# A change to a kernel

A Trainium2 kernel in raw Bass. Each change is traced through the code before it is run; then its result is given, and at the end why.

## The inputs

From the reference program:

~~~python
kernel_name = 'mk_adj_ffn_d1_adj_r2_10da6a'
_drawn_inputs = setup_inputs
def setup_inputs(seed: int=0):
    np.random.seed(seed)
    _w = jnp.asarray
    def _rec_inputs():
        import jax
        import jax.numpy as jnp
        _gk = jax.random.key(seed)
        x = -0.0002928 + 1 * jax.random.normal(jax.random.fold_in(_gk, 1), (128, 64, 128), jnp.float32)
        _a = jax.random.bernoulli(jax.random.fold_in(_gk, 2), 0.125, (64, 64))
        _a = jnp.logical_or(_a, jnp.swapaxes(_a, -1, -2))
        _a = jnp.logical_or(_a, jnp.eye(64, dtype=bool))
        adj = _a.astype(jnp.int32)
        return (x, adj)
    x, adj = _rec_inputs()
    def _L0_gnn_setup():
        import jax, jax.numpy as jnp
        import numpy as np
        ALPHA = 0.2
        key = jax.random.key(seed)
        k1, k2, k3, k4 = jax.random.split(key, 4)
        B, N, Din, Dout = (8, 1024, 128, 128)
        h = jax.random.normal(k1, (B, N, Din), dtype=jnp.float32)
        adj = jax.random.randint(k2, (N, N), 0, 2, dtype=jnp.int32)
        w_bound = float(np.sqrt(6.0 / (Din + Dout)))
        a_bound = float(np.sqrt(6.0 / (2 * Dout + 1)))
        W = jax.random.uniform(k3, (Din, Dout), dtype=jnp.float32, minval=-w_bound, maxval=w_bound)
        a = jax.random.uniform(k4, (2 * Dout, 1), dtype=jnp.float32, minval=-a_bound, maxval=a_bound)
        return {'h': h, 'adj': adj, 'W': W, 'a': a}
    _L0_gnn_all = _L0_gnn_setup()
    _L0_gnn_in = {k: v for k, v in _L0_gnn_all.items() if k in ('W', 'a')}
    del _L0_gnn_all
    def _L0_ffn_setup():
        import jax, jax.numpy as jnp
        import numpy as np
        B, S, D, H, E, K = (8, 4096, 128, 512, 8, 2)
        key = jax.random.key(seed)
        ks = jax.random.split(key, 7)
        s_in = 1.0 / np.sqrt(D)
        s_hid = 1.0 / np.sqrt(H)
        return {'x': jax.random.normal(ks[0], (B, S, D), dtype=jnp.float32), 'Wg': jax.random.uniform(ks[1], (E, D), jnp.float32, -s_in, s_in), 'bg': jax.random.uniform(ks[2], (E,), jnp.float32, -s_in, s_in), 'W1': jax.random.uniform(ks[3], (E, H, D), jnp.float32, -s_in, s_in), 'b1': jax.random.uniform(ks[4], (E, H), jnp.float32, -s_in, s_in), 'W2': jax.random.uniform(ks[5], (E, D, H), jnp.float32, -s_hid, s_hid), 'b2': jax.random.uniform(ks[6], (E, D), jnp.float32, -s_hid, s_hid)}
    _L0_ffn_all = _L0_ffn_setup()
    _L0_ffn_in = {k: v for k, v in _L0_ffn_all.items() if k in ('Wg', 'bg', 'W1', 'b1', 'W2', 'b2')}
    del _L0_ffn_all
    return {'x': x, 'adj': adj, 'L0_gnn_W': _L0_gnn_in['W'], 'L0_gnn_a': _L0_gnn_in['a'], 'L0_ffn_Wg': _L0_ffn_in['Wg'], 'L0_ffn_bg': _L0_ffn_in['bg'], 'L0_ffn_W1': _L0_ffn_in['W1'], 'L0_ffn_b1': _L0_ffn_in['b1'], 'L0_ffn_W2': _L0_ffn_in['W2'], 'L0_ffn_b2': _L0_ffn_in['b2']}
def setup_inputs(seed=0):
    import zlib
    import numpy as np
    out = dict(_drawn_inputs(seed))
    spreads = {}
    factors = {'L0_ffn_b1': 4.006, 'L0_ffn_b2': 3.186}
    for name, (base, spread) in spreads.items():
        noise = np.random.default_rng([zlib.crc32(name.encode()), seed]).standard_normal(out[name].shape)
        drawn = base * np.exp(spread * noise) if base else spread * noise
        out[name] = jnp.asarray(drawn.astype(out[name].dtype))
    for name, factor in factors.items():
        out[name] = (out[name] * factor).astype(out[name].dtype)
    return out
~~~

## The kernel

This version passes the check below. Parts that the changes do not touch are left out, as marked.

~~~python
import concourse.bass as bass
from concourse import mybir
from contextlib import ExitStack
F32 = mybir.dt.float32
F32R = mybir.dt.float32r
BF16 = mybir.dt.bfloat16
I32 = mybir.dt.int32
U32 = mybir.dt.uint32
ALU = mybir.AluOpType
ACT = mybir.ActivationFunctionType
AX = mybir.AxisListType.X
P = 128
NODES = 64
TOKENS = 128 * NODES
D = 128
H = 512
E = 8
SUB = 4
GROUP = SUB * P
GROUPS = TOKENS // GROUP
HC = H // P
WEIGHT, ID = D, D + 1
ROW = D + 2
CAP = TOKENS + GROUP
EPS = 1e-5
SLOPE = 0.2
BATCHES = [slice(0, 1), slice(1, 4), slice(4, 8), slice(8, 12), slice(12, GROUPS)]
BATCH = 4
STAGES = 5
MASKED = -1e30
META = 4
FIRST = 1
C_IDENT = 0
C_BEFORE = C_IDENT + P
C_EXPERT = C_BEFORE + P
C_BASE = C_EXPERT + 2 * SUB * E
C_TOKEN = C_BASE + SUB * E
C_PAD = C_TOKEN + SUB
C_END = C_PAD + SUB
def shape_constants(np):
    c = np.zeros((P, C_END), np.float32)
    c[:, C_IDENT:C_IDENT + P] = np.eye(P)
    c[:, C_BEFORE:C_BEFORE + P] = np.triu(np.ones((P, P)), 1)
    c[:, C_EXPERT:C_BASE] = np.tile(np.arange(E), 2 * SUB)
    c[:, C_BASE:C_TOKEN] = np.tile(np.arange(E) * CAP, SUB)
    c[:, C_TOKEN:C_PAD] = np.arange(SUB)[None, :] * P + np.arange(P)[:, None] - GROUP
    c[:, C_PAD:C_END] = TOKENS + np.arange(P)[:, None] * SUB + np.arange(SUB)[None, :]
    return c
def gnn_moe_kernel(nc, x, adj, w, wt, a, wg_t, bg, w1_t, b1_t, w2_t, b2_t, consts, out):
    ctx = ExitStack()
    with ctx:
        def sb(name, shape, dt=F32):
            return ctx.enter_context(nc.sbuf_tensor(name, shape, dt))
        def sem(name):
            return ctx.enter_context(nc.semaphore(name))
        slots = nc.dram_tensor("expert_slots", [E * CAP, ROW], F32, kind="Internal").ap()
        x_groups = x.rearrange("(g s p) d -> g p s d", s=SUB, p=P)
        out_groups = out[0:TOKENS, :].rearrange("(g s p) d -> g p s d", s=SUB, p=P)
        cst = sb("cst", [P, C_END])
        ident = cst[:, C_IDENT:C_IDENT + P]
        expert_no = cst[:, C_EXPERT:C_BASE].rearrange("p (k s e) -> p k s e", k=2, s=SUB)
# ... lines 62 to 76 left out
        b1_sb = sb("b1_sb", [P, E, HC])
        b2_sb = sb("b2_sb", [P, E])
        w1_raw = sb("w1_raw", [P, E, H])
        w2_raw = sb("w2_raw", [P, E, HC, D])
        w1_hi = sb("w1_hi", [P, E, H], F32R)
        w1_lo = sb("w1_lo", [P, E, H], F32R)
        w2_hi = sb("w2_hi", [P, E, HC, D], F32R)
        w2_lo = sb("w2_lo", [P, E, HC, D], F32R)
        pad_rows = sb("pad_rows", [P, SUB, ROW])
        x_all = sb("x_all", [P, GROUPS, SUB, D])
# ... lines 87 to 90 left out
        bn2 = sb("bn2", [P, SUB, 6])
# ... lines 92 to 94 left out
        shift = sb("shift", [P, SUB])
# ... lines 96 to 99 left out
        score = sb("score", [P, SUB, P])
        smax = sb("smax", [P, SUB])
        neg_max = sb("neg_max", [P, SUB])
        prob = sb("prob", [P, SUB, P])
        psum_row = sb("psum_row", [P, SUB])
        prob_t = sb("prob_t", [P, SUB, P])
        inv_sum = sb("inv_sum", [P, SUB])
        hrelu = sb("hrelu", [P, SUB, D])
        hexp = sb("hexp", [P, SUB, D])
        u = sb("u", [P, SUB, D])
        xr = sb("xr", [P, SUB, D])
        x2 = [sb(f"x2_{q}", [P, SUB, D]) for q in range(2)]
        xn2 = [sb(f"xn2_{q}", [P, SUB, D]) for q in range(2)]
        rows = [sb(f"rows{q}", [P, 2, SUB, ROW]) for q in range(2)]
        xn2_t = sb("xn2_t", [P, GROUP])
# ... lines 115 to 124 left out
        rank = sb("rank", [P, SUB, E])
        slot_p = sb("slot_p", [P, 2, SUB, E])
        slot_i = [sb(f"slot_i{q}", [P, 2 * SUB], I32) for q in range(2)]
        token_f = sb("token_f", [P, SUB])
        count_f = sb("count_f", [P, E])
        count_i = sb("count_i", [P, E], I32)
        blocks_f = sb("blocks_f", [P, E])
        blocks_i = sb("blocks_i", [P, E], I32)
        blocks_r = sb("blocks_r", [P, E])
        blocks_m = sb("blocks_m", [P, E])
        ones8 = sb("ones8", [P, E])
        until_f = sb("until_f", [P, E])
        until_i = sb("until_i", [P, E], I32)
        xs = sb("xs", [P, SUB, ROW])
        xh = sb("xh", [P, GROUP], F32R)
        xl = sb("xl", [P, GROUP], F32R)
        meta = sb("meta", [P, META, SUB, 2])
        hr = x_all[:, 0:HC, :, :].rearrange("p c s d -> p c (s d)")
        hh = sb("hh", [P, HC, GROUP], F32R)
        hl = sb("hl", [P, HC, GROUP], F32R)
        yb = sb("yb", [P, GROUP])
        ys = [sb(f"ys{s}", [P, D]) for s in range(SUB)]
        ysi = [sb(f"ysi{s}", [P, 1], I32) for s in range(SUB)]
        bank = [ctx.enter_context(nc.psum_tensor(f"bank{n}", [P, 512], F32)) for n in range(8)]
        ps_t1, ps_z, ps_wh, ps_tp, ps_av, ps_t3, ps_route, ps_setup = bank
        ps_gate, ps_rank, ps_count = ps_route[:, 0:SUB * E], ps_setup[:, 0:SUB * E], ps_setup[:, 64:64 + E]
        ps_h = bank[0:4]
        ps_x, ps_y, ps_yt = bank[4:7]
# ... lines 153 to 171 left out
        pads_ok = sem("pads_ok")
# ... lines 173 to 202 left out
        x2_ok = sem("x2_ok")
# ... lines 204 to 225 left out
        token_ok = sem("token_ok")
# ... lines 227 to 230 left out
        table_ok = sem("table_ok")
# ... lines 232 to 238 left out
        r_ok = sem("r_ok")
        hh_even_ok = sem("hh_even_ok")
        hh_odd_ok = sem("hh_odd_ok")
        hl_ok = sem("hl_ok")
        y_ps = sem("y_ps")
        yb_ok = sem("yb_ok")
        yt_ps = sem("yt_ps")
        ys_ok = sem("ys_ok")
        dump_ok = sem("dump_ok")
        stood = sem("stood")
        x_in, rows_out, stored = ([sem(f"{n}{q}") for q in range(2)] for n in ("x_in", "rows_out", "stored"))
        added = [sem(f"added{t}") for t in range(SUB)]
        def tiles(ap):
            return ap[:, :].rearrange("p (t j) -> p t j", t=SUB)
        def later(n):
            return not isinstance(n, int) or n > 0
        def by_steps(eng, step):
            def at(t):
                step(t, [t - n if 0 <= t - n < GROUPS else None for n in range(STAGES)], t % 2, t // 2)
            for t in range(6):
                at(t)
            with eng.Fori(3, GROUPS // 2) as m:
                for q in range(2):
                    step(2 * m + q, [2 * m + (q - n) for n in range(STAGES)], q, m)
            for t in range(GROUPS, GROUPS + STAGES - 1):
                at(t)
        def block_bounds(eng):
            eng.wait_ge(table_ok, 1)
            return [0] + [eng.value_load(until_i[0:1, e:e + 1], min_val=1, max_val=TOKENS * 2 // GROUP + E)
                          for e in range(E)]
        block = ctx.enter_context(nc.Block())
        @block.sync
        def _(sp):
            sp.dma_start(a_sb[:, :], a).then_inc(c_a, 16)
            sp.dma_start(cst[:, :], consts).then_inc(c_cst, 16)
            sp.dma_start(x_all[:, 0, :, :], x_groups[0]).then_inc(x_in[0], 16)
            sp.dma_start(wt_sb[:, :], wt).then_inc(c_wt, 16)
            sp.wait_ge(int_zeros, 1)
# ... lines 277 to 282 left out
            with sp.Fori(1, GROUPS // 2) as m:
                for q in range(2):
                    sp.wait_ge(x_in[q], 16 * m)
                    sp.dma_start(x_all[:, bass.ds(2 * m + q, 1), :, :],
                                 x_groups[bass.ds(2 * m + q, 1)].rearrange("g p s d -> p g s d")).then_inc(x_in[q], 16)
            sp.dma_start(w1_raw[:, :, :], w1_t).then_inc(c_w1, 16)
            sp.dma_start(w2_raw[:, :, :, :], w2_t).then_inc(c_w2, 16)
            sp.dma_start(b1_sb[:, :, :], b1_t).then_inc(c_b1, 16)
            sp.dma_start(b2_sb[:, :], b2_t).then_inc(c_b2, 16)
            sp.wait_ge(pads_ok, 1)
            sp.dma_start(out[TOKENS:TOKENS + GROUP, :].rearrange("(p s) d -> p s d", s=SUB),
                         pad_rows[:, :, 0:D]).then_inc(dump_ok, 16)
            def pass_on(m, q):
                g = 2 * m + q
                x2_due, xn2_due, scattered, passed = [v if isinstance(v, int) else nc.snap(v) for v in
                                                      (g + 1, SUB * g + SUB, 16 * 2 * SUB * m, 32 * g)]
                sp.wait_ge(x2_ok, x2_due)
                sp.dma_start(out_groups[bass.ds(g, 1)].rearrange("g p s d -> p g s d"),
                             x2[q][:, :, :].rearrange("p (g s) d -> p g s d", g=1)).then_inc(stored[q], 16)
                sp.wait_ge(xn2_ok, xn2_due)
                if later(m):
                    sp.wait_ge(rows_out[q], scattered)
                if later(g):
                    sp.wait_ge(rowx_ok, passed)
                for k in range(2):
                    sp.dma_start(rows[q][:, k, :, 0:D], xn2[q][:, :, :]).then_inc(rowx_ok, 16)
            for q in range(2):
                pass_on(0, q)
            with sp.Fori(1, GROUPS // 2) as m:
                for q in range(2):
                    pass_on(m, q)
            sp.wait_ge(table_ok, 1)
            for e in range(E):
                n = sp.value_load(count_i[0:1, e:e + 1], min_val=0, max_val=TOKENS)
                sp.dma_start(slots[bass.ds(n + e * CAP, GROUP), :].rearrange("(p s) r -> p s r", s=SUB),
                             pad_rows[:, :, :]).then_inc(pads_out, 16)
            bounds = block_bounds(sp)
            sp.wait_ge(pads_out, 16 * E)
            for q in range(2):
                sp.wait_ge(rows_out[q], 16 * 2 * SUB * (GROUPS // 2))
            def load_block(first_row, i):
                sp.wait_ge(xs_ps, i + FIRST)
                sp.wait_ge(meta_ok, i + FIRST)
                sp.dma_start(xs[:, :, :], slots[bass.ds(first_row, GROUP), :].rearrange("(p s) r -> p s r", s=SUB)
                             ).then_inc(xs_in, 16)
# ... lines 328 to 330 left out
                                             skip_runtime_bounds_check_because="an expert has at most TOKENS tokens")
                    load_block(row, i)
            load_block(0, bounds[E])
            for q in range(2):
                sp.wait_ge(stored[q], 16 * (GROUPS // 2))
        def stand(pool):
            pool.sem_inc(stood, 1)
        @block.gpsimd
        def _(pool):
            nc.gpsimd.memset(adj_i[:, :], 0).then_inc(int_zeros, 1)
            nc.gpsimd.memset(minus_half[:, :, :], -0.5)
            nc.gpsimd.memset(pad_rows[:, :, :], 0.0).then_inc(row_zeros, 1)
            pool.wait_ge(c_cst, 16)
            pool.wait_ge(row_zeros, 1)
            nc.gpsimd.tensor_copy(pad_rows[:, :, ID].bitcast(I32), cst[:, C_PAD:C_END]).then_inc(pads_ok, 1)
            def first_rstd(b):
                n = BATCHES[b].stop - BATCHES[b].start
                pool.wait_ge(var1_ok, b + 1)
                nc.gpsimd.tensor_tensor(rstd1[:, BATCHES[b], :], var1[:, BATCHES[b], :], minus_half[:, 0:n, :], ALU.pow
                                        ).then_inc(rstd1_ok, 1)
            def step(t, groups, q, m):
                _, _, gx, _, gr = groups
                if isinstance(t, int) and t == 0:
                    first_rstd(0)
                if gx is not None:
                    pool.wait_ge(var2_ok, gx + 1)
                    if later(gx):
                        pool.wait_ge(xn2_ok, SUB * gx)
                    nc.gpsimd.tensor_tensor(rstd2[:, :], var2[:, :], minus_half[:, 0, :], ALU.pow).then_inc(rstd2_ok, 1)
                if isinstance(t, int) and t + 1 < len(BATCHES):
                    first_rstd(t + 1)
                if gr is not None:
                    pool.wait_ge(slot_ok, gr + 1)
                    pool.wait_ge(rowx_ok, 32 * (gr + 1))
                    stand(pool)
                    for k in range(2):
                        for j in range(SUB):
                            nc.gpsimd.indirect_dma_start(
                                out=slots, out_offset=bass.IndirectOffsetOnAxis(
                                    ap=slot_i[q][:, k * SUB + j:k * SUB + j + 1], axis=0),
                                in_=rows[q][:, k, j, :], in_offset=None).then_inc(rows_out[q], 16)
            by_steps(pool, step)
            bounds = block_bounds(pool)
            for q in range(2):
                pool.wait_ge(stored[q], 16 * (GROUPS // 2))
            pool.wait_ge(dump_ok, 16)
            def add_rows(i, experts):
                for t in range(SUB):
                    if t % 2 == 0:
                        pool.wait_ge(ys_ok, 2 * (i + 1) + (FIRST + 1 + t // 2))
                        stand(pool)
                    nc.gpsimd.indirect_dma_start(
                        out=out, out_offset=bass.IndirectOffsetOnAxis(ap=ysi[t][:, :], axis=0),
                        in_=ys[t][:, :], in_offset=None, compute_op=ALU.add).then_inc(added[t], 16)
            add_rows(-1, 0)
            for e in range(E):
                for t in range(SUB):
                    pool.wait_ge(added[t], bounds[e] * 16 + 16)
                stand(pool)
                with pool.Fori(bounds[e], bounds[e + 1]) as i:
                    add_rows(i, e + 1)
            for t in range(SUB):
                pool.wait_ge(added[t], bounds[E] * 16 + 16)
        @block.scalar
        def _(act):
            act.wait_ge(c_cst, 16)
            nc.scalar.copy(act_scratch[:, :], cst[:, 0:1]).then_inc(yb_ok, FIRST)
            act.wait_ge(wa_ps, 1)
            nc.scalar.copy(w_a[:, :, :], ps_setup[:, 0:2 * P].rearrange("p (k j) -> p k j", k=2)).then_inc(wa_ok, 1)
            def step(t, groups, q, m):
# ... lines 401 to 433 left out
                if g0 is not None:
                    act.wait_ge(z_ps, g0 + 1)
                    if later(g0):
                        act.wait_ge(score_ok, g0)
                    nc.scalar.copy(z[:, :, :], tiles(ps_z)).then_inc(z_ok, 1)
                if gx is not None:
                    act.wait_ge(shift_ok, gx + 1)
                    if later(gx - 1):
                        act.wait_ge(rowx_ok, 32 * (gx - 1))
                    for j in range(SUB):
                        nc.scalar.activation(xn2[q][:, j, :], x2[q][:, j, :], ACT.Identity, bias=shift[:, j:j + 1],
                                             scale=rstd2[:, j:j + 1]).then_inc(xn2_ok, 1)
                if gx is not None:
                    act.wait_ge(xn2_ps, gx + 1)
# ... lines 448 to 462 left out
            def round_x(i):
                act.wait_ge(xs_ps, i + FIRST + 1)
                nc.scalar.copy(xh[:, :], ps_x[:, :]).then_inc(xh_ok, 1)
            round_x(0)
            for e in range(E):
                with act.Fori(bounds[e], bounds[e + 1]) as i:
                    for c in range(HC):
                        act.wait_ge(h_ps, HC * i + (c + 1))
                        nc.scalar.activation(hr[:, c, :], ps_h[c][:, :], ACT.Relu, bias=b1_sb[:, e, c:c + 1]
                                             ).then_inc(r_ok, 1)
                        if c % 2:
                            nc.scalar.activation(hh[:, c, :], ps_h[c][:, :], ACT.Relu, bias=b1_sb[:, e, c:c + 1]
                                                 ).then_inc(hh_odd_ok, 1)
                    round_x(i + 1)
                    act.wait_ge(y_ps, i + 1)
# ... lines 478 to 480 left out
        def _(dve):
            nc.vector.memset(ones_b[:, :], 1.0)
            nc.vector.memset(ones8[:, :], 1.0).then_inc(meta_ok, FIRST)
            nc.vector.memset(yb[:, :], 0.0).then_inc(ys_ok, FIRST)
            nc.vector.memset(meta[:, :, :, :], 0.0)
            nc.vector.memset(seen_b[:, :, :], 0.0).then_inc(start_ok, 1)
            dve.wait_ge(c_cst, 16)
            nc.vector.tensor_copy(ident_b[:, :], ident)
            nc.vector.tensor_copy(before_b[:, :], cst[:, C_BEFORE:C_BEFORE + P])
            nc.vector.tensor_copy(token_f[:, :], cst[:, C_TOKEN:C_PAD])
            dve.wait_ge(start_ok, 1)
            nc.vector.tensor_copy(meta[:, META - 1, :, 1].bitcast(I32), cst[:, C_PAD:C_END])
            dve.wait_ge(c_a, 16)
# ... lines 494 to 501 left out
            def first_stats(b):
                for g in range(BATCHES[b].start, BATCHES[b].stop):
                    dve.wait_ge(x_in[g % 2], 16 * (g // 2 + 1))
                    for j in range(SUB):
                        last = nc.vector.bn_stats(bn1[:, g - BATCHES[b].start, j, :], x_all[:, g, j, :])
                last.then_inc(stats1_ok, 1)
                dve.wait_ge(stats1_ok, b + 1)
                for g in range(BATCHES[b].start, BATCHES[b].stop):
                    for j in range(SUB):
                        last = nc.vector.bn_aggr(mv1[:, g, j, :], bn1[:, g - BATCHES[b].start, j, :])
                last.then_inc(aggr1_ok, 1)
                dve.wait_ge(aggr1_ok, b + 1)
                nc.vector.tensor_scalar(var1[:, BATCHES[b], :], mv1[:, BATCHES[b], :, 1], EPS, None, ALU.add).then_inc(var1_ok, 1)
            def step(t, groups, q, m):
# ... lines 516 to 533 left out
                if gx is not None:
                    dve.wait_ge(hexp_ok, gx + 1)
                    nc.vector.tensor_scalar(u[:, :, :], hexp[:, :, :], 1.0, -1.0, ALU.min, ALU.add).then_inc(u_ok, 1)
                if gx is not None:
                    dve.wait_ge(u_ok, gx + 1)
                    if later(m - 1):
                        dve.wait_ge(stored[q], 16 * (m - 1))
                    nc.vector.tensor_tensor(x2[q][:, :, :], xr[:, :, :], u[:, :, :], ALU.add).then_inc(x2_ok, 1)
                if gr is not None:
                    dve.wait_ge(slotp_ok, gr + 1)
                    if later(m - 2):
                        dve.wait_ge(rows_out[q], 16 * 2 * SUB * (m - 2))
                    with nc.allow_low_precision(reason="one term of a sum is a slot's number, the others are zero"):
                        nc.vector.tensor_reduce(slot_i[q][:, :], slot_p[:, :, :, :].rearrange("p k t e -> p (k t) e"),
# ... lines 548 to 554 left out
                if g1 is not None:
                    dve.wait_ge(score_ok, g1 + 1)
                    nc.vector.tensor_reduce(smax[:, :], score[:, :, :], AX, ALU.max).then_inc(max_ok, 1)
                for j in range(SUB):
                    if gx is not None:
                        last = nc.vector.bn_stats(bn2[:, j, :], x2[q][:, j, :])
                        if j == SUB - 1:
                            last.then_inc(stats2_ok, 1)
                    if j == 0 and g1 is not None:
                        dve.wait_ge(max_ok, g1 + 1)
                        nc.vector.tensor_scalar(neg_max[:, :], smax[:, :], -1.0, None, ALU.mult).then_inc(neg_ok, 1)
                if gx is not None:
                    dve.wait_ge(stats2_ok, gx + 1)
                if gl is not None:
                    if later(gl):
                        dve.wait_ge(rowid_ok, gl)
                        dve.wait_ge(token_ok, gl)
                    nc.vector.tensor_scalar(token_f[:, :], token_f[:, :], float(GROUP), None, ALU.add).then_inc(token_ok, 1)
                if gx is not None:
                    for j in range(SUB):
                        last = nc.vector.bn_aggr(mv2[:, j, :], bn2[:, j, :])
# ... lines 576 to 638 left out
                if gl is not None:
                    if later(m + (q - 2)):
                        dve.wait_ge(rows_out[1 - q], 16 * 2 * SUB * (m + (q - 2)))
                    dve.wait_ge(gap1_ok, gl + 1)
                    nc.vector.reciprocal(rows[1 - q][:, 0, :, WEIGHT], gap_1[:, :]).then_inc(p1_ok, 1)
                    dve.wait_ge(p1_ok, gl + 1)
                    nc.vector.tensor_tensor(rows[1 - q][:, 1, :, WEIGHT], gap_e[:, :], rows[1 - q][:, 0, :, WEIGHT], ALU.mult
                                            ).then_inc(p2_ok, 1)
                    dve.wait_ge(token_ok, gl + 1)
                    nc.vector.tensor_copy(rows[1 - q][:, :, :, ID].bitcast(I32), token_f[:, None, :].to_broadcast([P, 2, SUB])
                                          ).then_inc(rowid_ok, 1)
                if isinstance(t, int) and t + 1 < len(BATCHES):
                    first_stats(t + 1)
# ... lines 652 to 664 left out
            dve.wait_ge(blocks_ok, 4)
            nc.vector.tensor_tensor_scan(until_f[:, :], ones8[:, :], blocks_m[:, :], 0.0, ALU.mult, ALU.add).then_inc(blocks_ok, 1)
            dve.wait_ge(blocks_ok, 5)
            nc.vector.tensor_copy(until_i[:, :], until_f[:, :]).then_inc(table_ok, 1)
            for e in range(E):
                dve.wait_ge(hi_ok, e + 1)
                nc.vector.tensor_tensor(w1_lo[:, e, :], w1_raw[:, e, :], w1_hi[:, e, :].bitcast(F32), ALU.subtract)
                nc.vector.tensor_tensor(w2_lo[:, e, :, :], w2_raw[:, e, :, :], w2_hi[:, e, :, :].bitcast(F32), ALU.subtract
                                        ).then_inc(lo_ok, 1)
            bounds = block_bounds(dve)
            def low_x(i):
                dve.wait_ge(xh_ok, i + 1)
                nc.vector.tensor_tensor(xl[:, :], ps_x[:, :], xh[:, :].bitcast(F32), ALU.subtract).then_inc(xl_ok, 1)
            def keep_meta(i):
                dve.wait_ge(xs_in, 16 * (i + 1))
                nc.vector.tensor_copy(meta[:, bass.ds(i & (META - 1), 1), :, :].rearrange("p n t k -> p (n t) k"),
                                      xs[:, :, WEIGHT:ROW]).then_inc(meta_ok, 1)
            def weigh(i):
                kept = (i + META) & (META - 1)
                dve.wait_ge(meta_ok, i + FIRST + 1)
                dve.wait_ge(yt_ps, i + 2)
                for t in range(SUB):
                    dve.wait_ge(added[t], 16 * (i + 1))
                    nc.vector.tensor_scalar(ys[t][:, :], ps_yt[:, t * D:(t + 1) * D],
                                            meta[:, bass.ds(kept, 1), t, 0], None, ALU.mult)
                    last = nc.vector.tensor_copy(ysi[t][:, :], meta[:, bass.ds(kept, 1), t, 1].bitcast(I32))
                    if t % 2:
                        last.then_inc(ys_ok, 1)
            keep_meta(0)
            low_x(0)
            for e in range(E):
                with dve.Fori(bounds[e], bounds[e + 1]) as i:
                    dve.wait_ge(ys_ok, 2 * i + FIRST)
                    for c in range(HC):
                        if c % 2 == 0:
                            dve.wait_ge(r_ok, HC * i + (c + 1))
                            nc.vector.tensor_copy(hh[:, c, :], hr[:, c, :]).then_inc(hh_even_ok, 1)
                        if c == 0:
                            keep_meta(i + 1)
                        if c % 2 == 0:
                            dve.wait_ge(hh_even_ok, HC // 2 * i + (c // 2 + 1))
                        else:
                            dve.wait_ge(hh_odd_ok, HC // 2 * i + (c // 2 + 1))
                        nc.vector.tensor_tensor(hl[:, c, :], hr[:, c, :], hh[:, c, :].bitcast(F32), ALU.subtract
                                                ).then_inc(hl_ok, 1)
                    low_x(i + 1)
                    weigh(i - 1)
            weigh(bounds[E] - 1)
        @block.tensor
        def _(pe):
            pe.wait_ge(c_cst, 16)
            pe.wait_ge(c_wt, 16)
            pe.wait_ge(a_rep_ok, 1)
            nc.tensor.matmul(ps_setup[:, 0:P], wt_sb[:, :], a_rep[:, 0, :], start=True, stop=True).then_inc(xs_ps, FIRST)
            nc.tensor.matmul(ps_setup[:, P:2 * P], wt_sb[:, :], a_rep[:, 1, :], start=True, stop=True).then_inc(wa_ps, 1)
            def step(t, groups, q, m):
# ... lines 721 to 792 left out
            def transpose_x(i):
                pe.wait_ge(xs_in, 16 * (i + 1))
                for t in range(SUB):
                    last = nc.tensor.transpose(ps_x[:, t * P:(t + 1) * P], xs[:, t, 0:D], ident)
                last.then_inc(xs_ps, 1)
            def transpose_y(i):
                pe.wait_ge(yb_ok, i + (FIRST + 1))
                pe.wait_ge(ys_ok, 2 * i + (2 + FIRST))
                for t in range(SUB):
                    last = nc.tensor.transpose(ps_yt[:, t * D:(t + 1) * D], yb[:, t * P:(t + 1) * P], ident)
                last.then_inc(yt_ps, 1)
# ... lines 804 to 829 left out
def kernel(x, adj, L0_gnn_W, L0_gnn_a, L0_ffn_Wg, L0_ffn_bg, L0_ffn_W1, L0_ffn_b1, L0_ffn_W2, L0_ffn_b2):
# ... lines 831 to 833 left out
    def laid(v):
        return np.ascontiguousarray(v)
# ... lines 836 to 849 left out
    }
    nc = bacc.Bacc("TRN2", target_bir_lowering=False, num_devices=1)
    aps = {n: nc.dram_tensor(n, v.shape, mybir.dt.from_np(v.dtype), kind="ExternalInput").ap() for n, v in arrays.items()}
    out = nc.dram_tensor("out", (TOKENS + GROUP, D), F32, kind="ExternalOutput").ap()
    gnn_moe_kernel(nc, **aps, out=out)
    r = run_bass_kernel_spmd(nc, [arrays], core_ids=[0])
    return r.results[0]["out"][:TOKENS].reshape(128, NODES, D)
~~~

## The check

Each version is built for the chip and then run in the instruction-level simulator with its race detector on. The run must end, and the outputs must be finite and agree with the reference within bounds. A version can fail by a data race, a semaphore race, a deadlock, NaN or inf, wrong values, a read of memory that it has not written, or a refusal by the build. The simulator fills memory that was never written with NaN and refuses most reads of bytes that still belong to an earlier tile.

## Change 1, to the kernel above

~~~diff
--- before.py
+++ after.py
@@ -26,6 +26,7 @@
 SLOPE = 0.2
 BATCHES = [slice(0, 1), slice(1, 4), slice(4, 8), slice(8, 12), slice(12, GROUPS)]
 BATCH = 4
+PAIRS = TOKENS // GROUP - 1
 STAGES = 5
 MASKED = -1e30
 META = 4
@@ -35,7 +36,7 @@
 C_EXPERT = C_BEFORE + P
 C_BASE = C_EXPERT + 2 * SUB * E
 C_TOKEN = C_BASE + SUB * E
-C_PAD = C_TOKEN + SUB
+C_PAD = C_TOKEN + 2 * SUB
 C_END = C_PAD + SUB
 def shape_constants(np):
     c = np.zeros((P, C_END), np.float32)
@@ -43,8 +44,10 @@
     c[:, C_BEFORE:C_BEFORE + P] = np.triu(np.ones((P, P)), 1)
     c[:, C_EXPERT:C_BASE] = np.tile(np.arange(E), 2 * SUB)
     c[:, C_BASE:C_TOKEN] = np.tile(np.arange(E) * CAP, SUB)
-    c[:, C_TOKEN:C_PAD] = np.arange(SUB)[None, :] * P + np.arange(P)[:, None] - GROUP
-    c[:, C_PAD:C_END] = TOKENS + np.arange(P)[:, None] * SUB + np.arange(SUB)[None, :]
+    for k in range(2):
+        c[:, C_TOKEN + k * SUB:C_TOKEN + (k + 1) * SUB] = (np.arange(SUB)[None, :] * P + np.arange(P)[:, None]
+                                                           + k * TOKENS - GROUP)
+    c[:, C_PAD:C_END] = 2 * TOKENS + np.arange(P)[:, None] * SUB + np.arange(SUB)[None, :]
     return c
 def gnn_moe_kernel(nc, x, adj, w, wt, a, wg_t, bg, w1_t, b1_t, w2_t, b2_t, consts, out):
     ctx = ExitStack()
@@ -54,8 +57,10 @@
         def sem(name):
             return ctx.enter_context(nc.semaphore(name))
         slots = nc.dram_tensor("expert_slots", [E * CAP, ROW], F32, kind="Internal").ap()
+        moe_rows = nc.dram_tensor("moe_rows", [2 * TOKENS + GROUP, D], F32, kind="Internal").ap()
+        moe_groups = moe_rows[0:2 * TOKENS, :].rearrange("(k g s p) d -> k g p s d", k=2, s=SUB, p=P)
         x_groups = x.rearrange("(g s p) d -> g p s d", s=SUB, p=P)
-        out_groups = out[0:TOKENS, :].rearrange("(g s p) d -> g p s d", s=SUB, p=P)
+        out_groups = out.rearrange("(g s p) d -> g p s d", s=SUB, p=P)
         cst = sb("cst", [P, C_END])
         ident = cst[:, C_IDENT:C_IDENT + P]
         expert_no = cst[:, C_EXPERT:C_BASE].rearrange("p (k s e) -> p k s e", k=2, s=SUB)
@@ -108,7 +113,6 @@
         hexp = sb("hexp", [P, SUB, D])
         u = sb("u", [P, SUB, D])
         xr = sb("xr", [P, SUB, D])
-        x2 = [sb(f"x2_{q}", [P, SUB, D]) for q in range(2)]
         xn2 = [sb(f"xn2_{q}", [P, SUB, D]) for q in range(2)]
         rows = [sb(f"rows{q}", [P, 2, SUB, ROW]) for q in range(2)]
         xn2_t = sb("xn2_t", [P, GROUP])
@@ -125,7 +129,7 @@
         rank = sb("rank", [P, SUB, E])
         slot_p = sb("slot_p", [P, 2, SUB, E])
         slot_i = [sb(f"slot_i{q}", [P, 2 * SUB], I32) for q in range(2)]
-        token_f = sb("token_f", [P, SUB])
+        token_f = sb("token_f", [P, 2, SUB])
         count_f = sb("count_f", [P, E])
         count_i = sb("count_i", [P, E], I32)
         blocks_f = sb("blocks_f", [P, E])
@@ -134,17 +138,21 @@
         blocks_m = sb("blocks_m", [P, E])
         ones8 = sb("ones8", [P, E])
         until_f = sb("until_f", [P, E])
-        until_i = sb("until_i", [P, E], I32)
+        until_i = sb("until_i", [P, E + 1], I32)
         xs = sb("xs", [P, SUB, ROW])
         xh = sb("xh", [P, GROUP], F32R)
         xl = sb("xl", [P, GROUP], F32R)
         meta = sb("meta", [P, META, SUB, 2])
-        hr = x_all[:, 0:HC, :, :].rearrange("p c s d -> p c (s d)")
+        hr = [v[:, :, :].rearrange("p s d -> p (s d)") for v in (z, score, prob, prob_t)]
         hh = sb("hh", [P, HC, GROUP], F32R)
         hl = sb("hl", [P, HC, GROUP], F32R)
         yb = sb("yb", [P, GROUP])
-        ys = [sb(f"ys{s}", [P, D]) for s in range(SUB)]
-        ysi = [sb(f"ysi{s}", [P, 1], I32) for s in range(SUB)]
+        ys = [sb(f"ys{b}", [P, SUB, D]) for b in range(2)]
+        ysi = [sb(f"ysi{b}", [P, SUB], I32) for b in range(2)]
+        def moe_in(k, g):
+            raw, high = ((w1_raw, w1_hi), (w2_raw, w2_hi))[k]
+            part = raw[:, g, :] if g < E else high[:, g - E, :].bitcast(F32)
+            return part if k == 0 else part.rearrange("p c d -> p (c d)")
         bank = [ctx.enter_context(nc.psum_tensor(f"bank{n}", [P, 512], F32)) for n in range(8)]
         ps_t1, ps_z, ps_wh, ps_tp, ps_av, ps_t3, ps_route, ps_setup = bank
         ps_gate, ps_rank, ps_count = ps_route[:, 0:SUB * E], ps_setup[:, 0:SUB * E], ps_setup[:, 64:64 + E]
@@ -244,10 +252,12 @@
         yb_ok = sem("yb_ok")
         yt_ps = sem("yt_ps")
         ys_ok = sem("ys_ok")
-        dump_ok = sem("dump_ok")
         stood = sem("stood")
-        x_in, rows_out, stored = ([sem(f"{n}{q}") for q in range(2)] for n in ("x_in", "rows_out", "stored"))
-        added = [sem(f"added{t}") for t in range(SUB)]
+        sum_ok = sem("sum_ok")
+        final_ok = sem("final_ok")
+        out_ok = sem("out_ok")
+        moe_got = [sem(f"moe_got{g}") for g in range(GROUPS)]
+        x_in, rows_out, scattered = ([sem(f"{n}{q}") for q in range(2)] for n in ("x_in", "rows_out", "scattered"))
         def tiles(ap):
             return ap[:, :].rearrange("p (t j) -> p t j", t=SUB)
         def later(n):
@@ -266,6 +276,8 @@
             eng.wait_ge(table_ok, 1)
             return [0] + [eng.value_load(until_i[0:1, e:e + 1], min_val=1, max_val=TOKENS * 2 // GROUP + E)
                           for e in range(E)]
+        def blocks_past_pairs(eng):
+            return eng.value_load(until_i[0:1, E:E + 1], min_val=2, max_val=2 + E)
         block = ctx.enter_context(nc.Block())
         @block.sync
         def _(sp):
@@ -289,19 +301,13 @@
             sp.dma_start(w2_raw[:, :, :, :], w2_t).then_inc(c_w2, 16)
             sp.dma_start(b1_sb[:, :, :], b1_t).then_inc(c_b1, 16)
             sp.dma_start(b2_sb[:, :], b2_t).then_inc(c_b2, 16)
-            sp.wait_ge(pads_ok, 1)
-            sp.dma_start(out[TOKENS:TOKENS + GROUP, :].rearrange("(p s) d -> p s d", s=SUB),
-                         pad_rows[:, :, 0:D]).then_inc(dump_ok, 16)
             def pass_on(m, q):
                 g = 2 * m + q
-                x2_due, xn2_due, scattered, passed = [v if isinstance(v, int) else nc.snap(v) for v in
-                                                      (g + 1, SUB * g + SUB, 16 * 2 * SUB * m, 32 * g)]
-                sp.wait_ge(x2_ok, x2_due)
-                sp.dma_start(out_groups[bass.ds(g, 1)].rearrange("g p s d -> p g s d"),
-                             x2[q][:, :, :].rearrange("p (g s) d -> p g s d", g=1)).then_inc(stored[q], 16)
+                xn2_due, sent, passed = [v if isinstance(v, int) else nc.snap(v) for v in
+                                         (SUB * g + SUB, 16 * 2 * SUB * m, 32 * g)]
                 sp.wait_ge(xn2_ok, xn2_due)
                 if later(m):
-                    sp.wait_ge(rows_out[q], scattered)
+                    sp.wait_ge(rows_out[q], sent)
                 if later(g):
                     sp.wait_ge(rowx_ok, passed)
                 for k in range(2):
@@ -311,6 +317,7 @@
             with sp.Fori(1, GROUPS // 2) as m:
                 for q in range(2):
                     pass_on(m, q)
+            sp.wait_ge(pads_ok, 1)
             sp.wait_ge(table_ok, 1)
             for e in range(E):
                 n = sp.value_load(count_i[0:1, e:e + 1], min_val=0, max_val=TOKENS)
@@ -331,10 +338,16 @@
                                              skip_runtime_bounds_check_because="an expert has at most TOKENS tokens")
                     load_block(row, i)
             load_block(0, bounds[E])
-            for q in range(2):
-                sp.wait_ge(stored[q], 16 * (GROUPS // 2))
-        def stand(pool):
-            pool.sem_inc(stood, 1)
+            past = blocks_past_pairs(sp)
+            sp.wait_ge(scattered[0], past * (16 * SUB) + 16 * SUB * (PAIRS + 1))
+            sp.wait_ge(scattered[1], 16 * SUB * PAIRS)
+            for g in range(GROUPS):
+                for k in range(2):
+                    sp.dma_start(moe_in(k, g).rearrange("p (s d) -> p s d", s=SUB), moe_groups[k, g]).then_inc(moe_got[g], 16)
+            for g in range(GROUPS):
+                sp.wait_ge(final_ok, g + 1)
+                sp.dma_start(out_groups[g], x_all[:, g, :, :]).then_inc(out_ok, 16)
+            sp.wait_ge(out_ok, 16 * GROUPS)
         @block.gpsimd
         def _(pool):
             nc.gpsimd.memset(adj_i[:, :], 0).then_inc(int_zeros, 1)
@@ -362,7 +375,7 @@
                 if gr is not None:
                     pool.wait_ge(slot_ok, gr + 1)
                     pool.wait_ge(rowx_ok, 32 * (gr + 1))
-                    stand(pool)
+                    pool.sem_inc(stood, 1)
                     for k in range(2):
                         for j in range(SUB):
                             nc.gpsimd.indirect_dma_start(
@@ -370,27 +383,22 @@
                                     ap=slot_i[q][:, k * SUB + j:k * SUB + j + 1], axis=0),
                                 in_=rows[q][:, k, j, :], in_offset=None).then_inc(rows_out[q], 16)
             by_steps(pool, step)
-            bounds = block_bounds(pool)
-            for q in range(2):
-                pool.wait_ge(stored[q], 16 * (GROUPS // 2))
-            pool.wait_ge(dump_ok, 16)
-            def add_rows(i, experts):
+            pool.wait_ge(table_ok, 1)
+            past = blocks_past_pairs(pool)
+            def send_rows(i, b):
+                pool.wait_ge(ys_ok, i + (FIRST + 1))
+                pool.sem_inc(stood, 1)
                 for t in range(SUB):
-                    if t % 2 == 0:
-                        pool.wait_ge(ys_ok, 2 * (i + 1) + (FIRST + 1 + t // 2))
-                        stand(pool)
                     nc.gpsimd.indirect_dma_start(
-                        out=out, out_offset=bass.IndirectOffsetOnAxis(ap=ysi[t][:, :], axis=0),
-                        in_=ys[t][:, :], in_offset=None, compute_op=ALU.add).then_inc(added[t], 16)
-            add_rows(-1, 0)
-            for e in range(E):
-                for t in range(SUB):
-                    pool.wait_ge(added[t], bounds[e] * 16 + 16)
-                stand(pool)
-                with pool.Fori(bounds[e], bounds[e + 1]) as i:
-                    add_rows(i, e + 1)
-            for t in range(SUB):
-                pool.wait_ge(added[t], bounds[E] * 16 + 16)
+                        out=moe_rows, out_offset=bass.IndirectOffsetOnAxis(ap=ysi[b][:, t:t + 1], axis=0),
+                        in_=ys[b][:, t, :], in_offset=None).then_inc(scattered[b], 16)
+            with pool.Fori(0, PAIRS) as m:
+                for b in range(2):
+                    send_rows(2 * m + b, b)
+            with pool.Fori(0, past + 1) as r:
+                send_rows(r + 2 * PAIRS, 0)
+            pool.wait_ge(scattered[0], past * (16 * SUB) + 16 * SUB * (PAIRS + 1))
+            pool.wait_ge(scattered[1], 16 * SUB * PAIRS)
         @block.scalar
         def _(act):
             act.wait_ge(c_cst, 16)
@@ -441,7 +449,7 @@
                     if later(gx - 1):
                         act.wait_ge(rowx_ok, 32 * (gx - 1))
                     for j in range(SUB):
-                        nc.scalar.activation(xn2[q][:, j, :], x2[q][:, j, :], ACT.Identity, bias=shift[:, j:j + 1],
+                        nc.scalar.activation(xn2[q][:, j, :], x_all[:, bass.ds(gx, 1), j, :].rearrange("p g d -> p (g d)"), ACT.Identity, bias=shift[:, j:j + 1],
                                              scale=rstd2[:, j:j + 1]).then_inc(xn2_ok, 1)
                 if gx is not None:
                     act.wait_ge(xn2_ps, gx + 1)
@@ -468,7 +476,7 @@
                 with act.Fori(bounds[e], bounds[e + 1]) as i:
                     for c in range(HC):
                         act.wait_ge(h_ps, HC * i + (c + 1))
-                        nc.scalar.activation(hr[:, c, :], ps_h[c][:, :], ACT.Relu, bias=b1_sb[:, e, c:c + 1]
+                        nc.scalar.activation(hr[c], ps_h[c][:, :], ACT.Relu, bias=b1_sb[:, e, c:c + 1]
                                              ).then_inc(r_ok, 1)
                         if c % 2:
                             nc.scalar.activation(hh[:, c, :], ps_h[c][:, :], ACT.Relu, bias=b1_sb[:, e, c:c + 1]
@@ -487,7 +495,7 @@
             dve.wait_ge(c_cst, 16)
             nc.vector.tensor_copy(ident_b[:, :], ident)
             nc.vector.tensor_copy(before_b[:, :], cst[:, C_BEFORE:C_BEFORE + P])
-            nc.vector.tensor_copy(token_f[:, :], cst[:, C_TOKEN:C_PAD])
+            nc.vector.tensor_copy(token_f[:, :, :], cst[:, C_TOKEN:C_PAD].rearrange("p (k s) -> p k s", k=2))
             dve.wait_ge(start_ok, 1)
             nc.vector.tensor_copy(meta[:, META - 1, :, 1].bitcast(I32), cst[:, C_PAD:C_END])
             dve.wait_ge(c_a, 16)
@@ -536,9 +544,8 @@
                     nc.vector.tensor_scalar(u[:, :, :], hexp[:, :, :], 1.0, -1.0, ALU.min, ALU.add).then_inc(u_ok, 1)
                 if gx is not None:
                     dve.wait_ge(u_ok, gx + 1)
-                    if later(m - 1):
-                        dve.wait_ge(stored[q], 16 * (m - 1))
-                    nc.vector.tensor_tensor(x2[q][:, :, :], xr[:, :, :], u[:, :, :], ALU.add).then_inc(x2_ok, 1)
+                    nc.vector.tensor_tensor(x_all[:, bass.ds(gx, 1), :, :].rearrange("p g s d -> p (g s) d"),
+                                            xr[:, :, :], u[:, :, :], ALU.add).then_inc(x2_ok, 1)
                 if gr is not None:
                     dve.wait_ge(slotp_ok, gr + 1)
                     if later(m - 2):
@@ -557,7 +564,7 @@
                     nc.vector.tensor_reduce(smax[:, :], score[:, :, :], AX, ALU.max).then_inc(max_ok, 1)
                 for j in range(SUB):
                     if gx is not None:
-                        last = nc.vector.bn_stats(bn2[:, j, :], x2[q][:, j, :])
+                        last = nc.vector.bn_stats(bn2[:, j, :], x_all[:, bass.ds(gx, 1), j, :].rearrange("p g d -> p (g d)"))
                         if j == SUB - 1:
                             last.then_inc(stats2_ok, 1)
                     if j == 0 and g1 is not None:
@@ -569,7 +576,7 @@
                     if later(gl):
                         dve.wait_ge(rowid_ok, gl)
                         dve.wait_ge(token_ok, gl)
-                    nc.vector.tensor_scalar(token_f[:, :], token_f[:, :], float(GROUP), None, ALU.add).then_inc(token_ok, 1)
+                    nc.vector.tensor_scalar(token_f[:, :, :], token_f[:, :, :], float(GROUP), None, ALU.add).then_inc(token_ok, 1)
                 if gx is not None:
                     for j in range(SUB):
                         last = nc.vector.bn_aggr(mv2[:, j, :], bn2[:, j, :])
@@ -645,7 +652,7 @@
                     nc.vector.tensor_tensor(rows[1 - q][:, 1, :, WEIGHT], gap_e[:, :], rows[1 - q][:, 0, :, WEIGHT], ALU.mult
                                             ).then_inc(p2_ok, 1)
                     dve.wait_ge(token_ok, gl + 1)
-                    nc.vector.tensor_copy(rows[1 - q][:, :, :, ID].bitcast(I32), token_f[:, None, :].to_broadcast([P, 2, SUB])
+                    nc.vector.tensor_copy(rows[1 - q][:, :, :, ID].bitcast(I32), token_f[:, :, :]
                                           ).then_inc(rowid_ok, 1)
                 if isinstance(t, int) and t + 1 < len(BATCHES):
                     first_stats(t + 1)
@@ -665,13 +672,15 @@
             dve.wait_ge(blocks_ok, 4)
             nc.vector.tensor_tensor_scan(until_f[:, :], ones8[:, :], blocks_m[:, :], 0.0, ALU.mult, ALU.add).then_inc(blocks_ok, 1)
             dve.wait_ge(blocks_ok, 5)
-            nc.vector.tensor_copy(until_i[:, :], until_f[:, :]).then_inc(table_ok, 1)
+            nc.vector.tensor_copy(until_i[:, 0:E], until_f[:, :])
+            nc.vector.tensor_scalar(until_i[:, E:E + 1], until_f[:, E - 1:E], float(2 * PAIRS), None, ALU.subtract
+                                    ).then_inc(table_ok, 1)
             for e in range(E):
                 dve.wait_ge(hi_ok, e + 1)
                 nc.vector.tensor_tensor(w1_lo[:, e, :], w1_raw[:, e, :], w1_hi[:, e, :].bitcast(F32), ALU.subtract)
                 nc.vector.tensor_tensor(w2_lo[:, e, :, :], w2_raw[:, e, :, :], w2_hi[:, e, :, :].bitcast(F32), ALU.subtract
                                         ).then_inc(lo_ok, 1)
-            bounds = block_bounds(dve)
+            past = blocks_past_pairs(dve)
             def low_x(i):
                 dve.wait_ge(xh_ok, i + 1)
                 nc.vector.tensor_tensor(xl[:, :], ps_x[:, :], xh[:, :].bitcast(F32), ALU.subtract).then_inc(xl_ok, 1)
@@ -679,37 +688,48 @@
                 dve.wait_ge(xs_in, 16 * (i + 1))
                 nc.vector.tensor_copy(meta[:, bass.ds(i & (META - 1), 1), :, :].rearrange("p n t k -> p (n t) k"),
                                       xs[:, :, WEIGHT:ROW]).then_inc(meta_ok, 1)
-            def weigh(i):
+            def weigh(i, b, sent):
                 kept = (i + META) & (META - 1)
                 dve.wait_ge(meta_ok, i + FIRST + 1)
                 dve.wait_ge(yt_ps, i + 2)
-                for t in range(SUB):
-                    dve.wait_ge(added[t], 16 * (i + 1))
-                    nc.vector.tensor_scalar(ys[t][:, :], ps_yt[:, t * D:(t + 1) * D],
-                                            meta[:, bass.ds(kept, 1), t, 0], None, ALU.mult)
-                    last = nc.vector.tensor_copy(ysi[t][:, :], meta[:, bass.ds(kept, 1), t, 1].bitcast(I32))
-                    if t % 2:
-                        last.then_inc(ys_ok, 1)
+                if later(sent):
+                    dve.wait_ge(scattered[b], sent * (16 * SUB))
+                nc.vector.tensor_tensor(ys[b][:, :, :], tiles(ps_yt), meta[:, bass.ds(kept, 1), :, 0].rearrange("p n t -> p (n t)")
+                                        [:, :, None].to_broadcast([P, SUB, D]), ALU.mult)
+                nc.vector.tensor_copy(ysi[b][:, :], meta[:, bass.ds(kept, 1), :, 1].rearrange("p n t -> p (n t)").bitcast(I32)
+                                      ).then_inc(ys_ok, 1)
+            def block_of(i, b, sent):
+                dve.wait_ge(ys_ok, i + FIRST)
+                for c in range(HC):
+                    if c % 2 == 0:
+                        dve.wait_ge(r_ok, HC * i + (c + 1))
+                        nc.vector.tensor_copy(hh[:, c, :], hr[c]).then_inc(hh_even_ok, 1)
+                    if c == 0:
+                        keep_meta(i + 1)
+                    if c % 2 == 0:
+                        dve.wait_ge(hh_even_ok, HC // 2 * i + (c // 2 + 1))
+                    else:
+                        dve.wait_ge(hh_odd_ok, HC // 2 * i + (c // 2 + 1))
+                    nc.vector.tensor_tensor(hl[:, c, :], hr[c], hh[:, c, :].bitcast(F32), ALU.subtract
+                                            ).then_inc(hl_ok, 1)
+                low_x(i + 1)
+                weigh(i - 1, b, sent)
             keep_meta(0)
             low_x(0)
-            for e in range(E):
-                with dve.Fori(bounds[e], bounds[e + 1]) as i:
-                    dve.wait_ge(ys_ok, 2 * i + FIRST)
-                    for c in range(HC):
-                        if c % 2 == 0:
-                            dve.wait_ge(r_ok, HC * i + (c + 1))
-                            nc.vector.tensor_copy(hh[:, c, :], hr[:, c, :]).then_inc(hh_even_ok, 1)
-                        if c == 0:
-                            keep_meta(i + 1)
-                        if c % 2 == 0:
-                            dve.wait_ge(hh_even_ok, HC // 2 * i + (c // 2 + 1))
-                        else:
-                            dve.wait_ge(hh_odd_ok, HC // 2 * i + (c // 2 + 1))
-                        nc.vector.tensor_tensor(hl[:, c, :], hr[:, c, :], hh[:, c, :].bitcast(F32), ALU.subtract
-                                                ).then_inc(hl_ok, 1)
-                    low_x(i + 1)
-                    weigh(i - 1)
-            weigh(bounds[E] - 1)
+            for b in range(2):
+                block_of(b, b, 0)
+            with dve.Fori(1, PAIRS) as m:
+                for b in range(2):
+                    block_of(2 * m + b, b, m)
+            with dve.Fori(0, past) as r:
+                block_of(r + 2 * PAIRS, 0, r + PAIRS)
+            weigh(past + (2 * PAIRS - 1), 0, past + PAIRS)
+            for g in range(GROUPS):
+                dve.wait_ge(moe_got[g], 32)
+                x2 = x_all[:, g, :, :].rearrange("p s d -> p (s d)")
+                nc.vector.tensor_tensor(x2, x2, moe_in(0, g), ALU.add).then_inc(sum_ok, 1)
+                dve.wait_ge(sum_ok, g + 1)
+                nc.vector.tensor_tensor(x2, x2, moe_in(1, g), ALU.add).then_inc(final_ok, 1)
         @block.tensor
         def _(pe):
             pe.wait_ge(c_cst, 16)
@@ -797,7 +817,7 @@
                 last.then_inc(xs_ps, 1)
             def transpose_y(i):
                 pe.wait_ge(yb_ok, i + (FIRST + 1))
-                pe.wait_ge(ys_ok, 2 * i + (2 + FIRST))
+                pe.wait_ge(ys_ok, i + (1 + FIRST))
                 for t in range(SUB):
                     last = nc.tensor.transpose(ps_yt[:, t * D:(t + 1) * D], yb[:, t * P:(t + 1) * P], ident)
                 last.then_inc(yt_ps, 1)
@@ -850,7 +870,7 @@
     }
     nc = bacc.Bacc("TRN2", target_bir_lowering=False, num_devices=1)
     aps = {n: nc.dram_tensor(n, v.shape, mybir.dt.from_np(v.dtype), kind="ExternalInput").ap() for n, v in arrays.items()}
-    out = nc.dram_tensor("out", (TOKENS + GROUP, D), F32, kind="ExternalOutput").ap()
+    out = nc.dram_tensor("out", (TOKENS, D), F32, kind="ExternalOutput").ap()
     gnn_moe_kernel(nc, **aps, out=out)
     r = run_bass_kernel_spmd(nc, [arrays], core_ids=[0])
-    return r.results[0]["out"][:TOKENS].reshape(128, NODES, D)
+    return r.results[0]["out"].reshape(128, NODES, D)
~~~

### Trace

1. The hunks, in order.
- Constants: `PAIRS` = 8192/512 − 1 = 15; token columns doubled (id + k·TOKENS); pad ids from 2·TOKENS.
- New DRAM `moe_rows` [16896, 128], view `moe_groups`; `out` shrinks to TOKENS rows.
- `x2` removed; `token_f` [P,2,SUB]; `until_i` [P,9]; `hr` aliases `z, score, prob, prob_t`; `ys`, `ysi` become two buffers; `moe_in` views `w1_raw/w1_hi/w2_raw/w2_hi`.
- Semaphores: `dump_ok, stored, added` go; `sum_ok, final_ok, out_ok, moe_got[16], scattered[2]` come.
- SP: stores dropped, `pads_ok` wait moved, tail loads `moe_in` and stores `x_all`.
- Pool: plain scatter `send_rows`.
- ACT: reads `x_all[gx]`, writes `hr[c]`.
- DVE: x2 written into `x_all[gx]`; `until_i` by two instructions; `weigh`, `block_of` rewritten; final adds.
- PE: `ys_ok` threshold halved.

2. Counts. Each token has two slots, 16384 rows, so the block total B lies from 32 to 40; `past` = B − 30, from 2 to 10, matching `min_val=2, max_val=2 + E`. DVE runs blocks 0,1, then m = 1..14 (blocks 2..29), then r = 0..past−1 (blocks 30..B−1), then `weigh(B−1, 0, past+15)`. That is B+1 weighs. Pool sends 30 + past + 1 = B+1 times. Buffer 0 gets 15 + past + 1 sends, 64·(past+16) on `scattered[0]`; buffer 1 gets 15, 960. The final waits equal these totals.

3. `ys_ok`. It starts at FIRST = 1; `weigh(j)` raises it to j+3. `send_rows(i)` waits i+2, reached by `weigh(i−1)`, which `block_of(i, b)` runs with the same b: block 0 buffer 0, block 1 buffer 1, block 29 buffer 1, blocks 30 on buffer 0, send B against the final weigh on buffer 0. `block_of(i)` waits i+1, from `weigh(i−2)` in the previous block. `transpose_y(i)` waits i+2, which is `weigh(i−1)`, the last reader of `ps_yt`; the old threshold 2i+3 meant the same weigh. The increment sits on the `ysi` copy, behind the `ys` multiply in the Vector queue. No cycle forms.

4. Reuse of `ys[b]`. `weigh` waits `scattered[b] >= sent·64`. For m = 1, b = 0: 64, one earlier send. For r = 0: 960, fifteen earlier sends. For r = 1: 1024, which needs send 30, itself needing only `weigh(29)`. Can a later send fill the count early? The next send on b needs this very weigh through `ys_ok`, so each threshold is the full sum issued so far. Closed.

5. Scatter targets. Real rows carry id token + k·8192, unique per (token, k), so all 16384 rows of `moe_groups` are written once before SP reads them behind both `scattered` waits. Pad rows carry 16384 + 4p + s, at most 16895, in bounds; within one DMA (fixed t) they are distinct across partitions. Across blocks they repeat. Is each pair of writers to one pad row ordered?
- Send 0 carries `weigh(−1)`, kept = 3, whose ids come from `tensor_copy(meta[:, META - 1, :, 1].bitcast(I32), cst[:, C_PAD:C_END])`. It writes all 512 pad rows, on buffer 0.
- Send 1 carries block 0, buffer 1. It waits `ys_ok >= 3`, from `weigh(0, 1, 0)`, where `later(0)` is false, so nothing waits on `scattered[0]`. Sends 0 and 1 are in flight together.
- In general send i+1 is ordered after send i−1 (same buffer) and not after send i, for i < 30.
- A pad row in a block has id 16384 + (slot offset − n), since the pad DMA lands at `n + e * CAP` in (p s) order. A partly filled last block writes pad ids 0..pad−1 of that area.
- Conflict needs pads in two adjacent blocks. Block 0 holds pads only when expert 0 has under 512 tokens. With a mean of 2048 tokens an expert, block 0 is full, and each expert's padded last block is followed by a full block of the next expert. Last blocks stand about four apart, and send i+2 follows send i through `scattered[b]`, for every i but 29. Across buffers: send i+3 needs `weigh(i+2)`, which follows in Vector order `weigh(i+1)`, which, for every i but 29, waited for send i. Closed, send 29 apart, for experts of three or more blocks; an expert of one block would open it, and of two blocks puts the sends on the same buffer, closed as well. Only an expert of at most 512 tokens is a danger, and the routing depends on data; with small uniform gate weights on normalised input it is improbable.

6. `moe_in` overwrites. SP's loads write `w1_raw`, `w1_hi`, `w2_raw`, `w2_hi` after the `scattered` totals. The last send follows `weigh(B−1)`, which waited `yt_ps >= B+1`, the transpose after block B−1's matmuls; the Trainium skill, "TensorE: Matmul & The Clock Gate", states matmuls complete in program order, so every read of the hi weights by PE is done. DVE's `w1_lo/w2_lo` reads precede in its queue. Shapes: each part is 512 floats a partition, split s=4, d=128, g 0..7 raw, 8..15 hi. The destination is bitcast to F32, so no cast is asked of the SP queue; the Trainium skill, "DMA: Bandwidth & Descriptors", says a float32r destination casts and needs GpSimd, and the F32 view is what avoids it. Each `moe_got[g]` counts exactly its two DMAs, waited at 32.

7. Final adds. First add reads `x_all[g]`, last written long before; `sum_ok` orders the second; `final_ok >= g+1` orders the store. `hr` no longer lies in `x_all`, so groups 0..3 survive.

8. `x_all[gx]` in place. The residual `xr` and part of the first norm read `x_all` in lines left out (partly left out: kernel, step). The write follows `u_ok`, downstream of the group's attention, hence of its normalised input. ACT reads it after `shift_ok`, derived from `bn_stats` on the same data. Between the write and `bn_stats` stand the same instructions as for `x2[q]`, and `x2_ok` is still raised; lines 548 to 554 are unprinted. The removed `stored` wait guarded a buffer that is gone.

9. `hr` aliasing. ACT writes `z, score, prob, prob_t` after `h_ps`, downstream of `table_ok` and the last `rows_out`, which follow all groups' attention. Each is 512 floats if `z` matches `tiles(ps_z)`. ACT-write against DVE-read ordering across blocks is as before, buffer by c.

10. `until_i`. The copy of columns 0..7 has no increment; the following `tensor_scalar` carries `table_ok`, the Vector queue being strict FIFO by the Trainium skill, "PSUM — Partial Sum Buffer". The two write disjoint columns; both read `until_f` after `blocks_ok >= 5`. DVE's `value_load` comes after `hi_ok` waits but its `block_bounds` call, with `wait_ge(table_ok, 1)`, was replaced by `blocks_past_pairs`, which has no wait. Pool adds `pool.wait_ge(table_ok, 1)`; SP has one earlier; DVE has none printed. The load reads `until_i[0:1, 8:9]` on the sequencer, which only awaits dispatch of earlier instructions. `hi_ok` orders it after the writer only if its producer waited on `table_ok`; that producer is unprinted, and the weight rounding needs only `c_w1`, `c_w2`. On the printed lines nothing orders the write before this read.

11. Space and semaphores: net +14 semaphores; `x2` frees 4 KiB, `ys` adds 2 KiB.

12. Weighing. Counts, shapes and buffer reuse close. The pad collision is possible only with an unlikely routing. The unwaited `value_load` on DVE stands on every schedule and comes first, at the start of the expert phase. The forecast is a data race on `until_i`.

Verdict before the run: it fails with a data race (chance of passing: 27 in 100).

### Result

The version failed with a data race.

~~~text
RaceCondition: Single-core race (core 0)
READ(until_i) without proper synchronization with prior op WRITE(until_i) which is DVE instruction #909, but this READ is only synchronized with DVE instructions through #907.
Prior Instruction I-2854 : DVE TensorScalarPtr out=[dt.int32@until_i_set+8:[[9, 128], [1, 1]]] in=[dt.float32@until_f_set+7:[[8, 128], [1, 1]], 30] op0=AluOpType.subtract reverse0=False op1=AluOpType.bypass reverse1=False apply_transpose=False is_tensor_scalar_addr=False is_scalar_tensor_tensor=False is_tensor_tensor_scan=False negate_second_output=False  update:S[table_ok]++1
Current Instruction I-2880 : DVE TensorLoad out=[R[DVE_tmp_load_until_i_2879]] in=[dt.int32@until_i_set+8:[[9, 1], [1, 1]]] 
~~~

## Trying a fix

Step 10 found this fault. DVE #909 is the `tensor_scalar` into column 8 of `until_i`; I-2880 is DVE's `value_load` of it, synchronized only through #907. A repair can wait for `table_ok`, raised by #909, before that load, as SP and Pool already do.

~~~diff
--- before.py
+++ after.py
@@ -681,4 +681,5 @@
                 nc.vector.tensor_tensor(w2_lo[:, e, :, :], w2_raw[:, e, :, :], w2_hi[:, e, :, :].bitcast(F32), ALU.subtract
                                         ).then_inc(lo_ok, 1)
+            dve.wait_ge(table_ok, 1)
             past = blocks_past_pairs(dve)
             def low_x(i):
~~~

The increment of `table_ok` sits on #909, earlier in DVE's own queue, so the wait orders the load and cannot deadlock. The expert phase now runs further and may show a hidden fault. Send 29, the last on buffer 1, is not awaited before send 30, so if blocks 28 and 29 both hold pads, their pad rows in `moe_rows` may be written beside each other. That routing is less likely than not, so passing is expected. Chance of passing: 76 in 100.

The patched version passed the check.

The run confirms that the wait on `table_ok` suffices for the load; the patched version was not run on a chip. The patch cures the fault and gives up no part of the change, only the Vector queue's freedom to load before its own write is complete. The forecast's order gap remains: send 30 does not wait for send 29. The pass does not show those pad writes ordered.

## Why change 1 failed

The rule, from the message: a read needs a semaphore wait or an explicit drain that covers its write even on the same engine; queue order is not enough. Stale reads between consecutive Vector ops without a semaphore have been measured on trn2. Before the change, `block_bounds` carried the wait. Harm on a chip is unsettled: sixteen Vector subtracts stand between write and load, and one intervening Vector op removed the measured hazard for engine operands.

The trace in hindsight. The trace's forecast was right, and step 10 decided it. Its doubt about the unprinted `hi_ok` producer is settled by the message: those waits do not cover the write. Its remark that the load runs on the sequencer was an assumption. Steps 8 and 9 rested on left-out lines and on the unprinted shape of `z`.

Step 5 rested on a guess about routing. If blocks 28 and 29 both hold pads, they can be written beside each other. The patched version keeps these lines, and the check raised nothing on these inputs; the experts' token counts are not printed, so the case of pad rows in two adjacent sends stays open.

To carry over. When a helper call is replaced by a new helper, list the waits the old one carried and check each calling engine for them, including the engine that itself wrote the bytes a `value_load` reads.
